# A change to a kernel

A Trainium2 kernel in raw Bass. Each change is traced through the code before it is run; then its result is given, and at the end why.

## The inputs

From the reference program:

~~~python
kernel_name = 'mk_macaron_d1_jaxref_r8_9af496'
~~~

The reference program's inputs, by name, type and shape:

~~~text
L0_attn_x: float32 [16, 256, 128]
L0_attn_W_in: float32 [256, 128]
L0_attn_conv_w: float32 [128, 1, 5]
L0_attn_conv_b: float32 [128]
L0_attn_a_param: float32 [128]
L0_attn_W_out: float32 [128, 128]
L0_attn_ln_w: float32 [128]
L0_attn_ln_b: float32 [128]
L0_ffn_router_weight: float32 [32, 128]
L0_ffn_router_bias: float32 [32]
L0_ffn_gate_w: float32 [32, 64, 128]
L0_ffn_up_w: float32 [32, 64, 128]
L0_ffn_down_w: float32 [32, 128, 64]
L0_ffn_shared_gate_w: float32 [128, 128]
L0_ffn_shared_up_w: float32 [128, 128]
L0_ffn_shared_down_w: float32 [128, 128]
~~~

## The kernel

This version passes the check below. Parts that the changes do not touch are left out, as marked.

~~~python
from contextlib import ExitStack
import concourse.bass as bass
from concourse import mybir
F32 = mybir.dt.float32
F32R = mybir.dt.float32r
ALU = mybir.AluOpType
ACT = mybir.ActivationFunctionType
AX = mybir.AxisListType
P = 128
SEQS, SEQ = 16, 256
BLK = 512
NBLK = SEQS * SEQ // BLK
TT = BLK // P
SB = BLK // SEQ
E, I = 32, 64
NPAIR = E * I // P
NT = NPAIR + 1
NG, PG = 4, E // 4
GTOP, TOP = 2, 4
SCALE = 2.5
K = 5
PADK = K // 2
EPS = 1e-5
# ... lines 24 to 36 stand in the diff
        self.engine, self.sem, self.base, self.n = engine, sem, base, 0
    def done(self, instruction):
        instruction.then_inc(self.sem, 1)
        self.n += 1
    def wait(self):
        self.engine.wait_ge(self.sem, self.base + self.n)
def macaron_kernel(nc, x, W_in, conv_w, conv_b, a_param, W_out, ln_w, ln_b, router_w, router_b,
# ... lines 44 to 46 left out
    with ExitStack() as ctx:
        def is_block(b, n):
            return isinstance(b, int) and b == n
        def sb(name, shape, dt=F32):
            return ctx.enter_context(nc.sbuf_tensor(name, shape, dt))
        def psum(name):
# ... lines 53 to 71 stand in the diff
        beat_at = sb("beat_at", [P, NG, NG])
        bias_b = sb("bias_b", [P, E])
        lnw_b = sb("lnw_b", [P, P])
# ... lines 75 to 77 left out
        cbias = sb("cbias", [P, 1])
        cbias_half = sb("cbias_half", [P, 1])
        a_raw = sb("a_raw", [P, 1])
# ... lines 81 to 87 stand in the diff
        hid_lo = [sb(f"hid_lo{n}", [P, BLK], F32R) for n in range(RING)]
        LN = (1, 2, 3, 4)
        stats = {k: sb(f"stats{k}", [P, TT, 6]) for k in LN}
# ... lines 91 to 96 left out
        xT_hi = {k: sb(f"xT_hi{k}", [P, BLK], F32R) for k in (1, 2, 4)}
        xT_lo = {k: sb(f"xT_lo{k}", [P, BLK], F32R) for k in (1, 2, 4)}
        spare_xT = [sb("xT_hi_spare", [P, BLK], F32R), sb("xT_lo_spare", [P, BLK], F32R)]
# ... lines 100 to 144 left out
        masked0 = sb("masked0", [P, TT, E])
        masked = sb("masked", [P, TT, E + TOP])
        top8 = sb("top8", [P, TT, 8])
        replaced = sb("replaced", [P, TT, E + TOP])
        chosen = sb("chosen", [P, TT, E])
# ... lines 150 to 158 stand in the diff
        dve_const = sem("dve_const")
        a_done = sem("a_done")
# ... lines 161 to 167 stand in the diff
        weighted_done = sem("weighted_done")
        hid_done = sem("hid_done")
        hid_hi_done = sem("hid_hi_done")
# ... lines 171 to 183 left out
        route = {k: sem(f"route{k}") for k in (1, 4)}
        route_transposed = {k: sem(f"route_transposed{k}") for k in (1, 4)}
        wT_done = {k: sem(f"wT_done{k}") for k in (1, 4)}
# ... lines 187 to 191 left out
        mix_val_done = sem("mix_val_done")
# ... lines 193 to 198 left out
        res_done = sem("res_done")
        x1_b_done = sem("x1_b_done")
        scaled_done = sem("scaled_done")
        x2_done = sem("x2_done")
# ... lines 203 to 209 stand in the diff
                 "conv": (10.5, 11, 11.5, 12, 12.5, 13), "y high": 13, "y low": 13,
                 "mixer out": 15, "mixer sum": 15.5, "stats 3": 16.5}
# ... lines 212 to 218 stand in the diff
                "normalise 2": 3, "transpose 2": 4, "xT high 2": 4, "xT low 2": 4, "add ln_b": 6,
                "mixer gate": 5, "tanh gate": 5, "mixer value": 6, "copy value": 6,
                "conv": (6.5, 6.5, 7, 7, 7.5, 8), "y high": 8, "y low": 8, "mixer out": 9, "mixer sum": 9.5,
                "stats 3": 9.5, "meanvar 3": 9.5, "norm 3": 9, "normalise 3": 10, "scale 3": 9, "x2": 10.5,
# ... lines 223 to 236 stand in the diff
        setup_banks = [gate_ps[0], gate_ps[1], up_ps[0], up_ps[1]]
        def setup_bank(n):
            return setup_banks[n % len(setup_banks)][:, :]
        def ffns_before(k, b):
            if k == 1:
                return 0 if is_block(b, 0) else b * 2 - 1
            return b * 2 + (1 if is_block(b, NBLK - 1) else 2)
        def first_tile(k, b):
# ... lines 245 to 256 stand in the diff
                if not is_block(b, 0):
                    sp.wait_ge(ln_normed[1], b)
                sp.dma_start(x_ln[:, :, :], x_blk[b]).then_inc(x_ln_loaded, 16)
            def load_x_res(b):
# ... lines 261 to 266 stand in the diff
            load_x_ln(0)
            sp.dma_start(raw[:, WIN_G:WOUT, :], W_in.rearrange("(n p) h -> p n h", p=P))\
              .then_inc(raw_loaded[0], 16)
            sp.dma_start(raw[:, WOUT, :], W_out).then_inc(raw_loaded[0], 16)
            sp.wait_ge(dve_const, 1)
            sp.dma_start(raw[0:E, WROUTER, :], router_w).then_inc(raw_loaded[0], 16)
            gate_v = gate_w.rearrange("e i h -> (e i) h").rearrange("(n p) h -> p n h", p=P)
            up_v = up_w.rearrange("e i h -> (e i) h").rearrange("(n p) h -> p n h", p=P)
            down_v = down_w.rearrange("e h i -> h e i")
            for q in range(4):
                for n, (tile, view) in enumerate(((gate_tile, gate_v), (up_tile, up_v))):
                    sp.dma_start(raw[:, tile(4 * q):tile(4 * q) + 4, :], view[:, 4 * q:4 * q + 4, :])\
                      .then_inc(raw_loaded[1 + 3 * q + n], 16)
                dst = raw[:, down_tile(4 * q):down_tile(4 * q) + 4, :]
                sp.dma_start(dst.rearrange("p n (e i) -> p (n e) i", e=2), down_v[:, 8 * q:8 * q + 8, :])\
                  .then_inc(raw_loaded[3 + 3 * q], 16)
                if q == 0:
                    sp.dma_start(bias_b[:, :], router_b.partition_broadcast(P)).then_inc(vec_loaded, 16)
                    sp.dma_start(lnw_b[:, :], ln_w.partition_broadcast(P)).then_inc(vec_loaded, 16)
                    sp.dma_start(lnb_b[:, :], ln_b.partition_broadcast(P)).then_inc(vec_loaded, 16)
                    sp.dma_start(taps[:, :], conv_w.rearrange("d o k -> d (o k)")).then_inc(vec_loaded, 16)
                    sp.dma_start(cbias[:, :], conv_b.unsqueeze(1)).then_inc(vec_loaded, 16)
                    sp.dma_start(a_raw[:, :], a_param.unsqueeze(1)).then_inc(vec_loaded, 16)
# ... lines 290 to 304 stand in the diff
            def hidden_low(k, b, j):
                n = first_tile(k, b) + j
                s = j % RING
                pool.wait_ge(hid_hi_done, n + 1)
                nc.gpsimd.tensor_tensor(hid_lo[s][:, :], hid[s][:, :], hid_hi[s][:, :].bitcast(F32),
                                        ALU.subtract).then_inc(hid_lo_done, 1)
            def norm_scale(k, b):
                st = Steps(pool, ln_scale[k], b * 4)
                pool.wait_ge(ln_stats[k], b * 2 + 2)
                st.done(nc.gpsimd.tensor_tensor(neg_mean[k][:, :], zeros[:, 0:TT], meanvar[k][:, :, 0],
                                                ALU.subtract))
                st.done(nc.gpsimd.tensor_tensor(var_eps[k][:, :], meanvar[k][:, :, 1], eps[:, :], ALU.add))
                st.wait()
                st.done(nc.gpsimd.tensor_tensor(rstd[k][:, :], var_eps[k][:, :], neg_half[:, :], ALU.pow))
                st.wait()
# ... lines 320 to 325 left out
            def unit(main, steps, chain=None, tail=None, prepare=None, output=None, slots=NT, **_):
                for j in range(slots):
# ... lines 328 to 343 left out
                    if j == steps.get("y low"):
                        pool.wait_ge(y_hi_done, chain + 1)
                        nc.gpsimd.tensor_tensor(y_lo[:, :], y[:, :], y_hi[:, :].bitcast(F32),
                                                ALU.subtract).then_inc(y_lo_done, 1)
                    if j == steps.get("norm 1"):
                        norm_scale(1, prepare)
                    if j < NT:
                        hidden_low(*main, j)
            const = Steps(pool, pool_const, 0)
            nc.gpsimd.memset(x3[:, 0, 0:1], 0.0).then_inc(x3_free, 16)
            const.done(nc.gpsimd.memset(zeros[:, :], 0.0))
            const.done(nc.gpsimd.memset(neg_half[:, :], -0.5))
            const.done(nc.gpsimd.memset(eps[:, :], EPS))
            const.wait()
            const.done(nc.gpsimd.affine_select(out=ident[:, :], in_=zeros[:, :], fill=1.0,
                                               compare_op=ALU.not_equal, base=0,
                                               pattern=[[-1, P]], channel_multiplier=1))
            assert const.n == 4
            norm_scale(1, 0)
# ... lines 363 to 380 stand in the diff
            unit((4, 0), {**CHAIN, **PREPARE}, chain=1, prepare=2)
            with pool.Fori(2, NBLK - 1) as i:
                unit((1, i), {**TAIL, **OUTPUT, **NEXT}, before=(4, i - 2), output=i - 2, tail=i - 1, prepare=i + 1)
                unit((4, i - 1), {**CHAIN, **PREPARE}, before=(1, i), chain=i, prepare=i + 1)
            unit((1, NBLK - 1), {**TAIL, **OUTPUT}, before=(4, NBLK - 3), output=NBLK - 3, tail=NBLK - 2)
            unit((4, NBLK - 2), BOTH, before=(1, NBLK - 1), chain=NBLK - 1, tail=NBLK - 1,
                 slots=BOTH_SLOTS)
            unit((4, NBLK - 1), {**OUTPUT, "keep x2": 9}, output=NBLK - 2, tail=NBLK - 1)
            output_add(NBLK - 1)
        @block.scalar
        def _(act):
            def weight_high(n):
                act.wait_ge(w_transposed, n + 1)
                nc.scalar.activation(wt_hi[:, 4 * n:4 * n + 4, :].rearrange("p n c -> p (n c)"),
# ... lines 395 to 405 stand in the diff
                act.wait_ge(hid_done, n + 1)
                last = n - ring_before(j)
                if not (isinstance(last, int) and last < 0):
                    act.wait_ge(down_done, last + 1)
                nc.scalar.activation(hid_hi[s][:, :], hid[s][:, :], ACT.Copy).then_inc(hid_hi_done, 1)
            def ffn_copy(k, b):
                act.wait_ge(down_done, first_tile(k, b) + NT)
                nc.scalar.activation(ffn_sb[k][:, :], down_ps[:, :], ACT.Copy).then_inc(ffn_copied[k], 1)
            def halve_ffn(b):
                act.wait_ge(ffn_transposed[4], b + 1)
                nc.scalar.activation(ffn_half[:, :, :], side_td, ACT.Copy, scale=0.5).then_inc(halved_done, 1)
            def xT_high(k, b):
                act.wait_ge(xn_transposed[k], b + 1)
                nc.scalar.activation(hi_of(k, b), side[:, :], ACT.Copy).then_inc(xT_hi_done[k], 1)
            def silu_logits(k, b):
                act.wait_ge(route[k], b * ROUTE + 2)
                nc.scalar.activation(logit_silu[:, :, :], logit[:, :, :], ACT.Silu)\
# ... lines 423 to 429 stand in the diff
                    last = nc.scalar.activation(normed[k][:, t, :], src[:, t, :], ACT.Identity,
                                                bias=shift[k][:, t:t + 1], scale=rstd[k][:, t:t + 1])
                last.then_inc(ln_normed[k], 1)
            def unit(main, steps, before=None, chain=None, tail=None, prepare=None,
                     output=None, slots=NT):
# ... lines 435 to 442 stand in the diff
                        hidden_high(*main, j - 1)
                    if j == steps.get("copy ffn 4"):
                        ffn_copy(4, output)
                    if j == steps.get("halve ffn"):
                        halve_ffn(output)
                    if j == steps.get("normalise 1"):
                        normalise(1, prepare, x_ln)
                    if j == steps.get("xT high 1"):
                        xT_high(1, prepare)
                    if j == steps.get("copy ffn 1"):
                        ffn_copy(1, chain)
                    if j == steps.get("silu logits 1"):
# ... lines 455 to 463 left out
                    if j == steps.get("copy value"):
                        act.wait_ge(mix_val_ready, chain + 1)
                        nc.scalar.activation(val_pad[:, :, PADK:PADK + SEQ],
                                             side[:, :].rearrange("p (s t) -> p s t", s=SB), ACT.Copy)\
                          .then_inc(mix_val_done, 1)
                        act.wait_ge(mix_val_done, chain + 1)
# ... lines 470 to 474 left out
                    if j == steps.get("y high"):
                        act.wait_ge(mix, chain * MIX + MIX)
                        nc.scalar.activation(y_hi[:, :], y[:, :], ACT.Copy).then_inc(y_hi_done, 1)
                    if j == steps.get("normalise 4"):
                        normalise(4, tail, x2)
                    if j == steps.get("keep x2"):
                        if not is_block(tail, 0):
                            act.wait_ge(ffn_added[4], tail)
                        nc.scalar.activation(x2_kept[:, :, :], x2[:, :, :], ACT.Copy).then_inc(x2_kept_done, 1)
                    if j == steps.get("xT high 4"):
# ... lines 485 to 492 stand in the diff
                    normalise(1, 0, x_ln)
                if n == 1:
# ... lines 495 to 497 left out
                if n == 3:
                    silu_logits(1, 0)
# ... lines 500 to 505 stand in the diff
            unit((4, 0), {**CHAIN, **PREPARE}, chain=1, prepare=2)
            with act.Fori(2, NBLK - 1) as i:
                unit((1, i), {**TAIL, **OUTPUT, **NEXT}, before=(4, i - 2), output=i - 2, tail=i - 1, prepare=i + 1)
                unit((4, i - 1), {**CHAIN, **PREPARE}, before=(1, i), chain=i, prepare=i + 1)
            unit((1, NBLK - 1), {**TAIL, **OUTPUT}, before=(4, NBLK - 3), output=NBLK - 3, tail=NBLK - 2)
            unit((4, NBLK - 2), BOTH, before=(1, NBLK - 1), chain=NBLK - 1, tail=NBLK - 1,
                 slots=BOTH_SLOTS)
            unit((4, NBLK - 1), {**OUTPUT, "keep x2": 9}, output=NBLK - 2, tail=NBLK - 1,
                 slots=NT + 1)
            ffn_copy(4, NBLK - 1)
            halve_ffn(NBLK - 1)
        @block.vector
        def _(dve):
            V = nc.vector
            def weight_low(n):
                dve.wait_ge(w_hi_done, n + 1)
                V.tensor_tensor(wt_lo[:, 4 * n:4 * n + 4, :].rearrange("p n c -> p (n c)"), setup_bank(n),
                                wt_hi[:, 4 * n:4 * n + 4, :].rearrange("p n c -> p (n c)").bitcast(F32),
# ... lines 524 to 546 stand in the diff
                    last = V.bn_stats(stats[k][:, t, :], src[:, t, :])
                last.then_inc(ln_stats[k], 1)
            def norm_meanvar(k, b):
                dve.wait_ge(ln_stats[k], b * 2 + 1)
                V.memset(hold[:, :], 0.0)
                for t in range(TT):
                    last = V.bn_aggr(meanvar[k][:, t, :], stats[k][:, t, :])
                last.then_inc(ln_stats[k], 1)
            def xT_low(k, b):
                dve.wait_ge(xT_hi_done[k], b + 1)
                V.tensor_tensor(lo_of(k, b), side[:, :], hi_of(k, b).bitcast(F32), ALU.subtract)\
                 .then_inc(xT_lo_done[k], 1)
            def route_logits(k, b, st):
                dve.wait_ge(logits_ready[k], b + 1)
                st.done(V.tensor_scalar(tiny[:, :, :], side_te, -1e-9, 1e-8, ALU.is_ge, ALU.mult))
                st.wait()
                st.done(V.tensor_tensor(logit[:, :, :], tiny[:, :, :], side_te, ALU.add))
                st.wait()
                st.done(V.reciprocal(logit_inv[:, :, :], logit[:, :, :]))
                st.wait()
            def route_part(k, b, st, part):
                if part == 0:
                    dve.wait_ge(logit_silu_done[k], b + 1)
                    st.wait()
                    st.done(V.tensor_tensor(score[:, :, :], logit_silu[:, :, :], logit_inv[:, :, :], ALU.mult))
                    st.wait()
                    st.done(V.tensor_tensor(biased[:, :, :], score[:, :, :],
                                            bias_b[:, :].unsqueeze(1).broadcast_to([P, TT, E]), ALU.add))
                if part == 1:
                    st.wait()
# ... lines 577 to 579 left out
                    st.wait()
# ... lines 581 to 583 left out
                if part == 2:
                    st.wait()
# ... lines 586 to 588 left out
                    st.wait()
                    st.done(V.tensor_tensor(lo1b[:, :, :], lo2[:, :, 0:1], lo2[:, :, 1:2], ALU.max))
                if part == 3:
                    st.wait()
                    st.done(V.tensor_tensor(lo1[:, :, :], lo1a[:, :, :], lo1b[:, :, :], ALU.max))
                    st.wait()
                    st.done(V.tensor_tensor(gsum[:, :, :].rearrange("p t g -> p (t g)").unsqueeze(2),
                                            hi1[:, :, :], lo1[:, :, :], ALU.add))
                if part == 4:
                    st.wait()
                    for t in range(TT):
                        last = V.tensor_tensor(gdiff[:, t, :].rearrange("p (g h) -> p g h", g=NG),
# ... lines 601 to 603 left out
                    st.wait()
# ... lines 605 to 607 left out
                if part == 5:
                    st.wait()
                    st.done(V.tensor_reduce(grank[:, :], beats[:, :, :], AX.X, ALU.add))
                    st.wait()
                    st.done(V.tensor_scalar(gmask[:, :], grank[:, :], float(GTOP), None, ALU.is_lt))
                if part == 6:
                    st.wait()
# ... lines 615 to 617 left out
                    st.wait()
                    st.done(V.tensor_scalar(masked[:, :, 0:E], masked0[:, :, :], 0.0, None, ALU.add))
                if part == 7:
                    st.wait()
                    V.memset(hold[:, :], 0.0)
                    for t in range(TT):
                        last = V.max(top8[:, t, :], masked[:, t, 0:E])
                    st.done(last)
                if part == 8:
                    st.wait()
                    st.done(V.memset(top8[:, :, TOP:8], FAR))
                    st.wait()
                    V.memset(hold[:, :], 0.0)
                    for t in range(TT):
                        last = V.match_replace(replaced[:, t, :], top8[:, t, :], masked[:, t, :], GONE)
                    st.done(last)
                if part == 9:
                    st.wait()
                    st.done(V.scalar_tensor_tensor(chosen[:, :, :], replaced[:, :, 0:E], (FAR + GONE) / 2,
                                                   score[:, :, :], ALU.is_lt, ALU.mult))
                    st.wait()
                    st.done(V.tensor_reduce(wsum[:, :], chosen[:, :, :], AX.X, ALU.add))
                    st.wait()
                    st.done(V.tensor_scalar(wsum_e[:, :], wsum[:, :], 1e-20, None, ALU.add))
                if part == 10:
# ... lines 643 to 656 stand in the diff
                if t == 1:
                    dve.wait_ge(first_tap_done, i + 1)
                else:
                    st.wait()
                st.done(V.scalar_tensor_tensor(conv[t % 2][:, :, :], src, taps_half[:, t:t + 1],
                                               conv[(t + 1) % 2][:, :, :], ALU.mult, ALU.add))
            def gate_value(i, st):
                dve.wait_ge(mix_gate_done, i + 1)
                st.wait()
                st.done(V.scalar_tensor_tensor(gated[:, :].rearrange("p (s t) -> p s t", s=SB),
                                               gate_t[:, :].rearrange("p (s t) -> p s t", s=SB), 1.0,
                                               conv[(K - 1) % 2][:, :, :], ALU.add, ALU.mult))
            def recur(i, st):
                st.wait()
# ... lines 671 to 674 left out
            def beside(at, steps, st1, st4, mx, chain, tail, prepare, output):
                if at == steps.get("xT low 2"):
                    xT_low(2, chain)
                if at == steps.get("mixer sum"):
                    dve.wait_ge(mix_out_ready, chain + 1)
                    V.tensor_tensor(res[:, :, :], side_td, normed[2][:, :, :], ALU.add).then_inc(res_done, 1)
                if at == steps.get("stats 3"):
                    dve.wait_ge(res_done, chain + 1)
                    norm_stats(3, res)
                if at == steps.get("normalise 3"):
                    dve.wait_ge(ln_scale[3], tail * 4 + 4)
                    for t in range(TT):
                        last = V.tensor_scalar(normed[3][:, t, :], res[:, t, :], rstd[3][:, t:t + 1],
                                               shift[3][:, t:t + 1], ALU.mult, ALU.add)
                    last.then_inc(ln_normed[3], 1)
# ... lines 690 to 728 left out
                if at == steps.get("stats 1"):
                    dve.wait_ge(x_ln_loaded, prepare * 16 + 16)
                    norm_stats(1, x_ln)
                for k, b in ((1, prepare), (2, chain), (3, chain if tail is None else tail), (4, tail)):
                    if at == steps.get(f"meanvar {k}"):
                        norm_meanvar(k, b)
            def unit(main, steps, chain=None, tail=None, prepare=None, output=None, slots=NT, **_):
                st1 = Steps(dve, route[1], prepare * ROUTE) if "route 1" in steps else None
# ... lines 737 to 743 stand in the diff
                        hidden_tile(*main, j)
                    beside(j + 0.5, steps, st1, st4, mx, chain, tail, prepare, output)
            const = Steps(dve, dve_const, 0)
            const.done(V.memset(raw[:, WROUTER, :], 0.0))
# ... lines 748 to 754 stand in the diff
            first = Steps(dve, route[1], 0)
            for n in range(4):
                if n == 3:
                    route_logits(1, 0, first)
                weight_low(n)
# ... lines 760 to 766 stand in the diff
                route_part(1, 0, first, part)
            dve.wait_ge(x_ln_loaded, 32)
            norm_stats(1, x_ln)
            norm_meanvar(1, 1)
            const.done(V.tensor_scalar(taps_half[:, :], taps[:, :], 0.5, None, ALU.mult))
            const.done(V.tensor_scalar(cbias_half[:, :], cbias[:, :], 0.5, None, ALU.mult))
            dve.wait_ge(a_done, 1)
            const.wait()
            const.done(V.tensor_scalar(decay[:, :], ones[:, :], a_tanh[:, 0:1], None, ALU.mult))
            const.wait()
            const.done(V.memset(decay[:, :].rearrange("p (s t) -> p s t", s=SB)[:, :, 0:1], 0.0))
            const.wait()
# ... lines 779 to 784 left out
            unit((1, NBLK - 1), {**TAIL, **OUTPUT}, before=(4, NBLK - 3), output=NBLK - 3, tail=NBLK - 2)
            unit((4, NBLK - 2), BOTH, before=(1, NBLK - 1), chain=NBLK - 1, tail=NBLK - 1,
                 slots=BOTH_SLOTS)
            unit((4, NBLK - 1), {**OUTPUT, "keep x2": 9}, output=NBLK - 2, tail=NBLK - 1)
        @block.tensor
        def _(pe):
            def product(dst, w, moving_hi, moving_lo, w_lo, start, stop):
                nc.tensor.matmul(dst, w, moving_hi, start=start, stop=False)
                nc.tensor.matmul(dst, w, moving_lo, start=False, stop=False)
                return nc.tensor.matmul(dst, w_lo, moving_hi, start=False, stop=stop)
            def weights(n):
                pe.wait_ge(raw_loaded[n], {0: 48, NBATCH - 1: 48}.get(n, 16))
                if n >= len(setup_banks):
                    pe.wait_ge(w_lo_done, n - len(setup_banks) + 1)
                for t in range(4):
                    if 4 * n + t <= down_tile(NPAIR):
                        last = nc.tensor.transpose(setup_bank(n)[:, t * P:(t + 1) * P], raw[:, 4 * n + t, :],
                                                   ident[:, :])
                    else:
# ... lines 804 to 831 stand in the diff
                n = first_tile(k, b) + j
                s = j % RING
                w = down_tile(j)
                if j == 0:
                    if k == 4:
                        if is_block(b, NBLK - 1):
# ... lines 838 to 840 left out
                    elif not is_block(b, 0):
                        if is_block(b, 1):
# ... lines 843 to 849 left out
                nc.tensor.matmul(down_ps[:, :], wt_hi[:, w, :], hid_lo[s][:, :], start=False,
                                 stop=(j == NT - 1)).then_inc(down_done, 1)
            def transpose4(src, done):
                for t in range(TT):
                    last = nc.tensor.transpose(side[:, t * P:(t + 1) * P], src(t), ident[:, :])
                last.then_inc(done, 1)
# ... lines 856 to 861 left out
            def router(k, b):
                pe.wait_ge(xT_lo_done[k], b + 1)
                w_hi, w_lo = wt_hi[:, WROUTER, 0:E], wt_lo[:, WROUTER, 0:E]
                for t in range(TT):
                    rows = slice(t * P, (t + 1) * P)
                    x_hi, x_lo = hi_of(k, b)[:, rows], lo_of(k, b)[:, rows]
                    nc.tensor.matmul(side_te[:, t, :], x_hi, w_hi, start=True, stop=False)
                    nc.tensor.matmul(side_te[:, t, :], x_hi, w_lo, start=False, stop=False)
                    last = nc.tensor.matmul(side_te[:, t, :], x_lo, w_hi, start=False, stop=True)
# ... lines 871 to 877 stand in the diff
                    nc.tensor.matmul(side[:, rows], y_hi[:, rows], wt_hi[:, WOUT, :], start=True, stop=False)
                    nc.tensor.matmul(side[:, rows], y_hi[:, rows], wt_lo[:, WOUT, :], start=False, stop=False)
                    last = nc.tensor.matmul(side[:, rows], y_lo[:, rows], wt_hi[:, WOUT, :],
                                            start=False, stop=True)
                last.then_inc(mix_out_ready, 1)
            def unit(main, steps, free, before=None, chain=None, tail=None, prepare=None,
                     output=None, slots=NT):
                pe.wait_ge(xT_lo_done[main[0]], main[1] + 1)
# ... lines 886 to 900 stand in the diff
                        mixer_out(chain)
                    if j == steps.get("transpose ffn 4"):
                        pe.wait_ge(*free["transpose ffn 4"])
                        transpose_ffn(4, output)
                    if j == steps.get("transpose 4"):
                        pe.wait_ge(*free["transpose 4"])
# ... lines 907 to 909 left out
                    if j == steps.get("transpose 1"):
                        pe.wait_ge(*free["transpose 1"])
# ... lines 912 to 914 left out
                    if j == steps.get("transpose ffn 1"):
                        pe.wait_ge(*free["transpose ffn 1"])
# ... lines 917 to 920 left out
                    if j == steps.get("mixer gate"):
                        pe.wait_ge(xT_lo_done[2], chain + 1)
                        product(side[:, :], wt_hi[:, WIN_G, :], xT_hi[2][:, :], xT_lo[2][:, :], wt_lo[:, WIN_G, :],
                                True, True).then_inc(mix_gate_ready, 1)
                    if j == steps.get("mixer value"):
                        pe.wait_ge(mix_gate_done, chain + 1)
# ... lines 927 to 936 stand in the diff
            weights(1)
            transpose_norm(1, 0)
            weights(2)
            pe.wait_ge(w_lo_done, 1)
            router(1, 0)
# ... lines 942 to 948 stand in the diff
                                "transpose 4": (res_done, 1)},
                 before=(1, 0), chain=0, tail=0, prepare=2, slots=BOTH_SLOTS)
            unit((4, 0), {**CHAIN, **PREPARE}, free_second(1), chain=1, prepare=2)
            with pe.Fori(2, NBLK - 1) as i:
                unit((1, i), {**TAIL, **OUTPUT, **NEXT}, free_first(i), before=(4, i - 2), output=i - 2,
                     tail=i - 1, prepare=i + 1)
                unit((4, i - 1), {**CHAIN, **PREPARE}, free_second(i), before=(1, i), chain=i, prepare=i + 1)
            unit((1, NBLK - 1), {**TAIL, **OUTPUT}, free_first(NBLK - 1), before=(4, NBLK - 3), output=NBLK - 3,
                 tail=NBLK - 2)
            unit((4, NBLK - 2), BOTH, {"transpose ffn 1": (wT_done[4], NBLK - 1), "mixer out": (mix_val_done, NBLK),
                                       "transpose 4": (res_done, NBLK)},
                 before=(1, NBLK - 1), chain=NBLK - 1, tail=NBLK - 1, slots=BOTH_SLOTS)
            unit((4, NBLK - 1), {**OUTPUT, "keep x2": 9}, {"transpose ffn 4": (wT_done[4], NBLK)},
                 output=NBLK - 2, tail=NBLK - 1, slots=NT + LAG)
            pe.wait_ge(halved_done, NBLK - 1)
# ... lines 964 to 982 left out
~~~

## The check

Each version is built for the chip and then run in the instruction-level simulator with its race detector on. The run must end, and the outputs must be finite and agree with the reference within bounds. A version can fail by a data race, a semaphore race, a deadlock, NaN or inf, wrong values, a read of memory that it has not written, or a refusal by the build. The simulator fills memory that was never written with NaN and refuses most reads of bytes that still belong to an earlier tile.

## Change 1, to the kernel above

~~~diff
--- before.py
+++ after.py
@@ -24,13 +24,20 @@
 FAR, GONE = -2.0e38, -3.0e38
 LAG = 3
 RING = 3
+BANKS = 3
 NBATCH = 14
+def pair_tile(q):
+    return 4 + 12 * (q // 4) + q % 4
+SHARED = 52
 def gate_tile(j):
-    return 4 + 12 * (j // 4) + j % 4 if j < NPAIR else 52
+    return pair_tile(j - 1) if j else SHARED
 def up_tile(j):
-    return gate_tile(j) + (4 if j < NPAIR else 1)
+    return gate_tile(j) + (4 if j else 1)
 def down_tile(j):
-    return gate_tile(j) + (8 if j < NPAIR else 2)
+    return gate_tile(j) + (8 if j else 2)
+CHUNKS = ((0, 2), (2, 6), (6, 11), (11, 16))
+def chunk_of(q):
+    return next(c for c, (lo, hi) in enumerate(CHUNKS) if lo <= q < hi)
 WIN_G, WIN_V, WOUT, WROUTER = 0, 1, 2, 3
 class Steps:
     def __init__(self, engine, sem, base):
@@ -53,19 +60,19 @@
             return ctx.enter_context(nc.psum_tensor(name, [P, BLK], F32))
         def sem(name):
             return ctx.enter_context(nc.semaphore(name))
-        gate_ps = [psum("gate_ps0"), psum("gate_ps1")]
-        up_ps = [psum("up_ps0"), psum("up_ps1")]
-        wb_ps = [psum("wb_ps0"), psum("wb_ps1")]
+        gate_ps = [psum(f"gate_ps{n}") for n in range(BANKS)]
+        up_ps = [psum(f"up_ps{n}") for n in range(BANKS)]
         down_ps = psum("down_ps")
         side = psum("side")
         side_td = side[:, :].rearrange("p (t d) -> p t d", t=TT)
         side_te = side_td[:, :, 0:E]
-        raw = sb("raw", [P, NBATCH * 4, P])
+        raw = sb("raw", [P, NPAIR * 4, P])
+        wb = raw[:, :, :].rearrange("p (q c) d -> p q (c d)", q=NPAIR)
+        wT_hbm = nc.dram_tensor("wT_hbm", [E, BLK], F32, kind="Internal").ap()
         wt_hi = sb("wt_hi", [P, NBATCH * 4, P], F32R)
         wt_lo = sb("wt_lo", [P, NBATCH * 4, P], F32R)
         ident = sb("ident", [P, P])
         zeros = sb("zeros", [P, P])
-        pick = sb("pick", [P, NPAIR, P], F32R)
         neg_half = sb("neg_half", [P, TT])
         eps = sb("eps", [P, TT])
         hold = sb("hold", [P, 1])
@@ -81,7 +88,7 @@
         a_tanh = sb("a_tanh", [P, 1])
         ones = sb("ones", [P, BLK])
         decay = sb("decay", [P, BLK])
-        silu_sb = [sb("silu_sb0", [P, BLK]), sb("silu_sb1", [P, BLK])]
+        silu_sb = sb("silu_sb", [P, BLK])
         weighted = [sb("weighted0", [P, BLK]), sb("weighted1", [P, BLK])]
         hid = [sb(f"hid{n}", [P, BLK]) for n in range(RING)]
         hid_hi = [sb(f"hid_hi{n}", [P, BLK], F32R) for n in range(RING)]
@@ -150,9 +157,8 @@
         wsum = sb("wsum", [P, TT])
         wsum_e = sb("wsum_e", [P, TT])
         winv = sb("winv", [P, TT])
-        weight = sb("weight", [P, TT, E])
-        w_tok = sb("w_tok", [P, TT, P], F32R)
-        wT = {k: sb(f"wT{k}", [P, BLK], F32R) for k in (1, 4)}
+        w_tok = sb("w_tok", [P, E, TT])
+        wT = {k: sb(f"wT{k}", [P, P]) for k in (1, 4)}
         raw_loaded = [sem(f"raw_loaded{n}") for n in range(NBATCH)]
         vec_loaded = sem("vec_loaded")
         pool_const = sem("pool_const")
@@ -161,7 +167,8 @@
         w_transposed = sem("w_transposed")
         w_hi_done = sem("w_hi_done")
         w_lo_done = sem("w_lo_done")
-        wb_ready = sem("wb_ready")
+        wT_stored = sem("wT_stored")
+        wb_loaded = [sem(f"wb_loaded{c}") for c in range(len(CHUNKS))]
         gate_ready = sem("gate_ready")
         up_ready = sem("up_ready")
         silu_done = sem("silu_done")
@@ -203,7 +210,8 @@
         x2_kept_done = sem("x2_kept_done")
         x3_free = sem("x3_free")
         PREPARE = {"transpose 1": 1, "xT high 1": 1, "xT low 1": 1.5, "router 1": 2, "logits 1": 2.5,
-                   "silu logits 1": 3, "route 1": (4.5, 5, 5.5, 6, 6.5, 8.5, 9, 9.5, 13.5, 14, 14.5)}
+                   "silu logits 1": 3, "route 1": (4.5, 5, 5.5, 6, 6.5, 8, 8.5, 9, 9.5, 12.5, 13.5),
+                   "weights 1": 14}
         CHAIN = {"copy ffn 1": 2, "transpose ffn 1": 3, "add ffn 1": 3.5, "stats 2": 4, "meanvar 2": 4,
                  "norm 2": 4, "normalise 2": 5, "add ln_b": 9, "transpose 2": 7, "xT high 2": 7,
                  "xT low 2": 7.5, "mixer gate": 9, "tanh gate": 9, "mixer value": 10, "copy value": 10,
@@ -212,7 +220,7 @@
         TAIL = {"meanvar 3": 0, "norm 3": 0, "normalise 3": 1.5, "scale 3": 2, "x2": 3, "stats 4": 3.5,
                 "meanvar 4": 4, "norm 4": 4, "normalise 4": 5, "keep x2": 9, "transpose 4": 7,
                 "xT high 4": 7, "xT low 4": 7.5, "router 4": 9, "logits 4": 9.5, "silu logits 4": 10,
-                "route 4": (10.5, 11, 11.5, 12, 12.5, 13, 13.5, 14, 14.5, 15, 15.5)}
+                "route 4": (10.5, 11, 11.5, 11.5, 12, 12.5, 13, 13.5, 14, 14.5, 14.5), "weights 4": 15}
         OUTPUT = {"copy ffn 4": 2, "transpose ffn 4": 3, "halve ffn": 3, "add ffn 4": 6}
         NEXT = {"stats 1": 8, "meanvar 1": 8.5, "norm 1": 10, "normalise 1": 12}
         BOTH = {"copy ffn 1": 1, "transpose ffn 1": 2, "add ffn 1": 2, "stats 2": 2, "meanvar 2": 2, "norm 2": 2,
@@ -223,14 +231,14 @@
                 "stats 4": 10.5, "meanvar 4": 10.5, "norm 4": 10, "normalise 4": 12,
                 "transpose 4": 13, "xT high 4": 13, "xT low 4": 13, "router 4": 13,
                 "logits 4": 13, "silu logits 4": 13,
-                "route 4": (13.5, 13.5, 14, 14.5, 15, 15.5, 15.5, 16.5, 16.5, 16.5, 16.5)}
+                "route 4": (13.5, 13.5, 14, 14.5, 15, 15.5, 15.5, 16.5, 16.5, 16.5, 16.5), "weights 4": 17}
         FIRST = {"norm 1": 0, "normalise 1": 0, "transpose 1": 3, "xT high 1": 3, "xT low 1": 3.5, "router 1": 5,
                  "logits 1": 5.5, "silu logits 1": 6,
-                 "route 1": (6.5, 7, 8, 8.5, 9, 9.5, 10, 10.5, 11, 12, 13)}
+                 "route 1": (6.5, 7, 8, 8.5, 9, 9.5, 10, 10.5, 11, 12, 13), "weights 1": 14}
         BOTH_SLOTS = NT + LAG
         AFTER_BOTH = {"stats 1": 5, "meanvar 1": 5.5, "norm 1": 7, "normalise 1": 7}
         PARTS = 11
-        ROUTE = 32
+        ROUTE = 30
         LOGITS_READ = 2
         MIX = K + 1
         block = ctx.enter_context(nc.Block())
@@ -245,12 +253,12 @@
             return ffns_before(k, b) * NT
         def first_pair(k, b):
             return ffns_before(k, b) * NPAIR
-        def start_parity(k, b):
-            if k == 1:
-                return 0 if is_block(b, 0) else NT % 2
-            return NT % 2 if is_block(b, NBLK - 1) else 0
+        def is_first(k, b):
+            return k == 1 and is_block(b, 0)
         def ring_before(j):
             return RING if j >= RING else j + NT - max(m for m in range(NT) if m % RING == j)
+        def bank_before(j):
+            return BANKS if j >= BANKS else j + NT - max(m for m in range(NT) if m % BANKS == j)
         @block.sync
         def _(sp):
             def load_x_ln(b):
@@ -261,6 +269,22 @@
                 if not is_block(b, 0):
                     sp.wait_ge(ffn_added[1], b)
                 sp.dma_start(x_res[:, :, :], x_blk[b]).then_inc(x_res_loaded, 16)
+            def broadcast_weights(k, b):
+                sp.wait_ge(wT_done[k], b + 1)
+                if is_first(k, b):
+                    sp.wait_ge(w_transposed, NBATCH)
+                else:
+                    for loaded in wb_loaded:
+                        sp.wait_ge(loaded, ffns_before(k, b) * 32)
+                sp.dma_start(wT_hbm.rearrange("e (t p) -> (e t) p", t=TT), wT[k][:, :]).then_inc(wT_stored, 16)
+                sp.wait_ge(wT_stored, ffns_before(k, b) * 16 + 16)
+                for c, (lo, hi) in enumerate(CHUNKS):
+                    if not is_first(k, b):
+                        sp.wait_ge(weighted_done, first_pair(k, b) - NPAIR + hi)
+                    for half in range(2):
+                        rows = wT_hbm.rearrange("(q h) t -> h q t", h=2)[half, lo:hi, :]
+                        sp.dma_start(wb[half * I:half * I + I, lo:hi, :], rows.partition_broadcast(I))\
+                          .then_inc(wb_loaded[c], 16)
             def store(b):
                 sp.wait_ge(ffn_added[4], b + 1)
                 sp.dma_start(out_blk[b], x3[:, :, :]).then_inc(x3_free, 16)
@@ -290,15 +314,24 @@
             for n, w in enumerate((sh_gate, sh_up, sh_down)):
                 sp.dma_start(raw[:, 52 + n, :], w).then_inc(raw_loaded[NBATCH - 1], 16)
             load_x_res(0)
+            broadcast_weights(1, 0)
             load_x_ln(2)
+            broadcast_weights(1, 1)
             load_x_res(1)
-            with sp.Fori(2, NBLK - 1) as i:
+            broadcast_weights(4, 0)
+            broadcast_weights(1, 2)
+            for i in range(2, NBLK - 1):
                 load_x_res(i)
                 load_x_ln(i + 1)
                 store(i - 2)
+                broadcast_weights(4, i - 1)
+                broadcast_weights(1, i + 1)
             load_x_res(NBLK - 1)
-            for b in range(NBLK - 3, NBLK):
-                store(b)
+            store(NBLK - 3)
+            broadcast_weights(4, NBLK - 2)
+            broadcast_weights(4, NBLK - 1)
+            store(NBLK - 2)
+            store(NBLK - 1)
             sp.wait_ge(x3_free, 16 + 16 * NBLK)
         @block.gpsimd
         def _(pool):
@@ -363,18 +396,7 @@
             const.done(nc.gpsimd.affine_select(
                 out=beat_at[:, :, :], in_=zeros[:, 0:NG * NG].rearrange("p (g h) -> p g h", g=NG),
                 fill=1e-37, compare_op=ALU.is_gt, base=0, pattern=[[1, NG], [-1, NG]], channel_multiplier=0))
-            spread = [[-2, NPAIR], [-1, 2], [0, I]]
-            as_rows = lambda t: t[:, :, :].rearrange("p n (e i) -> p n e i", e=2)
-            const.done(nc.gpsimd.affine_select(out=as_rows(pick),
-                                               in_=zeros[:, :].rearrange("p (e i) -> p e i", e=2).unsqueeze(1)
-                                               .broadcast_to([P, NPAIR, 2, I]), fill=1.0,
-                                               compare_op=ALU.not_equal, base=0,
-                                               pattern=spread, channel_multiplier=1))
-            const.wait()
-            const.done(nc.gpsimd.affine_select(out=as_rows(pick), in_=as_rows(pick).bitcast(F32), fill=1.0,
-                                               compare_op=ALU.not_equal, base=-E,
-                                               pattern=spread, channel_multiplier=1))
-            assert const.n == 7
+            assert const.n == 5
             pool.wait_ge(vec_loaded, 16 * 6)
             unit((1, 0), FIRST, prepare=1)
             unit((1, 1), {**BOTH, **AFTER_BOTH}, before=(1, 0), chain=0, tail=0, prepare=2, slots=BOTH_SLOTS)
@@ -395,11 +417,12 @@
                                      setup_bank(n), ACT.Copy).then_inc(w_hi_done, 1)
             def silu_tile(k, b, j):
                 n = first_tile(k, b) + j
-                s = (start_parity(k, b) + j) % 2
+                s = j % BANKS
                 act.wait_ge(gate_ready, n + 1)
-                if not (isinstance(n, int) and n < 2):
-                    act.wait_ge(hid_done, n - 1)
-                nc.scalar.activation(silu_sb[s][:, :], gate_ps[s][:, :], ACT.Silu).then_inc(silu_done, 1)
+                if j == 0 and not is_first(k, b):
+                    act.wait_ge(hid_done, n - NT + 1)
+                nc.scalar.activation(gate_ps[s][:, :] if j else silu_sb[:, :], gate_ps[s][:, :], ACT.Silu)\
+                  .then_inc(silu_done, 1)
             def hidden_high(k, b, j):
                 n = first_tile(k, b) + j
                 s = j % RING
@@ -423,7 +446,9 @@
                   .then_inc(logit_silu_done[k], 1)
             def wT_copy(k, b):
                 act.wait_ge(route_transposed[k], b + 1)
-                nc.scalar.activation(wT[k][:, :], side[:, :], ACT.Copy).then_inc(wT_done[k], 1)
+                if not is_first(k, b):
+                    act.wait_ge(wT_stored, ffns_before(k, b) * 16)
+                nc.scalar.activation(wT[k][:, :], side[:, 0:P], ACT.Copy).then_inc(wT_done[k], 1)
             def normalise(k, b, src):
                 act.wait_ge(ln_scale[k], b * 4 + 4)
                 for t in range(TT):
@@ -435,8 +460,6 @@
                 for j in range(slots):
                     if j < NT:
                         silu_tile(*main, j)
-                    if j == 0:
-                        wT_copy(*main)
                     if j == 0 and before is not None:
                         hidden_high(*before, NT - 1)
                     if 0 < j <= NT:
@@ -485,8 +508,12 @@
                         xT_high(4, tail)
                     if j == steps.get("silu logits 4"):
                         silu_logits(4, tail)
+                    if j == steps.get("weights 1"):
+                        wT_copy(1, prepare)
+                    if j == steps.get("weights 4"):
+                        wT_copy(4, tail)
             act.wait_ge(pool_const, 1)
-            nc.scalar.activation(silu_sb[0][:, 0:1], zeros[:, 0:1], ACT.Silu)
+            nc.scalar.activation(silu_sb[:, 0:1], zeros[:, 0:1], ACT.Silu)
             for n in range(NBATCH):
                 weight_high(n)
                 if n == 0:
@@ -500,6 +527,7 @@
                 if n == 6:
                     act.wait_ge(vec_loaded, 16 * 6)
                     nc.scalar.activation(a_tanh[:, :], a_raw[:, :], ACT.Tanh).then_inc(a_done, 1)
+            wT_copy(1, 0)
             unit((1, 0), FIRST, prepare=1)
             unit((1, 1), {**BOTH, **AFTER_BOTH, "keep x2": 15}, before=(1, 0), chain=0, tail=0, prepare=2,
                  slots=BOTH_SLOTS)
@@ -524,23 +552,22 @@
                                 ALU.subtract).then_inc(w_lo_done, 1)
             def weigh_tile(k, b, j):
                 n = first_tile(k, b) + j
-                s = (start_parity(k, b) + j) % 2
                 dve.wait_ge(silu_done, n + 1)
-                dve.wait_ge(wb_ready, first_pair(k, b) + j + 1)
-                V.tensor_tensor(weighted[s][:, :], silu_sb[s][:, :], wb_ps[j % 2][:, :], ALU.mult)\
+                dve.wait_ge(wb_loaded[chunk_of(j - 1)], ffns_before(k, b) * 32 + 32)
+                V.tensor_tensor(weighted[j % 2][:, :], gate_ps[j % BANKS][:, :], wb[:, j - 1, :], ALU.mult)\
                  .then_inc(weighted_done, 1)
             def hidden_tile(k, b, j):
                 n = first_tile(k, b) + j
-                s = (start_parity(k, b) + j) % 2
+                s = j % BANKS
                 dve.wait_ge(up_ready, n + 1)
-                if j < NPAIR:
-                    dve.wait_ge(weighted_done, first_pair(k, b) + j + 1)
+                if j:
+                    dve.wait_ge(weighted_done, first_pair(k, b) + j)
                 else:
                     dve.wait_ge(silu_done, n + 1)
                 last = n - ring_before(j)
                 if not (isinstance(last, int) and last < 0):
                     dve.wait_ge(hid_lo_done, last + 1)
-                factor = weighted[s] if j < NPAIR else silu_sb[s]
+                factor = weighted[j % 2] if j else silu_sb
                 V.tensor_tensor(hid[j % RING][:, :], factor[:, :], up_ps[s][:, :], ALU.mult).then_inc(hid_done, 1)
             def norm_stats(k, src):
                 for t in range(TT):
@@ -643,14 +670,9 @@
                     st.wait()
                     st.done(V.reciprocal(winv[:, :], wsum_e[:, :]))
                     st.wait()
-                    st.done(V.scalar_tensor_tensor(weight[:, :, :], chosen[:, :, :], SCALE,
+                    st.done(V.scalar_tensor_tensor(w_tok[:, :, :].rearrange("p e t -> p t e"), chosen[:, :, :], SCALE,
                                                    winv[:, :].unsqueeze(2).broadcast_to([P, TT, E]),
                                                    ALU.mult, ALU.mult))
-                    st.wait()
-                    st.done(V.tensor_copy(w_tok[:, :, 0:E], weight[:, :, :]))
-                    st.wait()
-                    st.done(V.tensor_tensor(w_tok[:, :, E:2 * E], weight[:, :, :], w_tok[:, :, 0:E].bitcast(F32),
-                                            ALU.subtract))
                     assert st.n == ROUTE
             def conv_tap(i, st, t):
                 src = val_pad[:, :, t:t + SEQ]
@@ -737,7 +759,7 @@
                 st4 = Steps(dve, route[4], tail * ROUTE) if "route 4" in steps else None
                 mx = Steps(dve, mix, chain * MIX) if "conv" in steps else None
                 for j in range(slots):
-                    if j < NPAIR:
+                    if 0 < j < NT:
                         weigh_tile(*main, j)
                     beside(j, steps, st1, st4, mx, chain, tail, prepare, output)
                     if j < NT:
@@ -748,7 +770,6 @@
             const.done(V.memset(val_pad[:, :, :], 0.0))
             const.done(V.memset(masked[:, :, :], FAR))
             const.done(V.memset(ones[:, :], 1.0))
-            const.done(V.memset(w_tok[:, :, :].bitcast(F32), 0.0))
             dve.wait_ge(x_ln_loaded, 16)
             norm_stats(1, x_ln)
             norm_meanvar(1, 0)
@@ -760,7 +781,7 @@
                 if n == 1:
                     xT_low(1, 0)
             dve.wait_ge(vec_loaded, 16 * 6)
-            dve.wait_ge(pool_const, 7)
+            dve.wait_ge(pool_const, 5)
             for part in range(PARTS):
                 for n in range(4 + 2 * part, min(6 + 2 * part, NBATCH)):
                     weight_low(n)
@@ -804,28 +825,24 @@
                         last = nc.tensor.transpose(setup_bank(n)[:, t * P:(t + 1) * P], raw[:, WROUTER, :],
                                                    ident[:, :])
                 last.then_inc(w_transposed, 1)
-            def spread_weights(k, b, j):
-                r = first_pair(k, b) + j
-                if not (isinstance(r, int) and r < 2):
-                    pe.wait_ge(weighted_done, r - 1)
-                nc.tensor.matmul(wb_ps[j % 2][:, :], pick[:, j, :], wT[k][:, :], start=True, stop=True)\
-                  .then_inc(wb_ready, 1)
+            def bank_free(k, b, j):
+                before = j - bank_before(j)
+                if before == 0:
+                    pe.wait_ge(silu_done, first_tile(k, b) + 1)
+                elif before > 0:
+                    pe.wait_ge(weighted_done, first_pair(k, b) + before)
+                elif not is_first(k, b):
+                    pe.wait_ge(weighted_done, first_pair(k, b) - NPAIR + before + NT)
             def up_tiles(k, b, j):
                 n = first_tile(k, b) + j
-                s = (start_parity(k, b) + j) % 2
-                late = not (isinstance(n, int) and n < 2)
-                if late:
-                    pe.wait_ge(silu_done, n - 1)
+                s = j % BANKS
                 g, u = gate_tile(j), up_tile(j)
+                bank_free(k, b, j)
                 product(gate_ps[s][:, :], wt_hi[:, g, :], hi_of(k, b), lo_of(k, b), wt_lo[:, g, :],
                         True, True).then_inc(gate_ready, 1)
-                if j == 1:
-                    pe.wait_ge(wT_done[k], b + 1)
-                    spread_weights(k, b, 0)
-                if 0 < j < NPAIR:
-                    spread_weights(k, b, j)
-                if late:
-                    pe.wait_ge(hid_done, n - 1)
+                last = n - bank_before(j)
+                if not (isinstance(last, int) and last < 0):
+                    pe.wait_ge(hid_done, last + 1)
                 product(up_ps[s][:, :], wt_hi[:, u, :], hi_of(k, b), lo_of(k, b), wt_lo[:, u, :],
                         True, True).then_inc(up_ready, 1)
             def down(k, b, j):
@@ -871,7 +888,8 @@
                 last.then_inc(logits_ready[k], 1)
             def transpose_route(k, b):
                 pe.wait_ge(route[k], b * ROUTE + ROUTE)
-                transpose4(lambda t: w_tok[:, t, :].bitcast(F32), route_transposed[k])
+                nc.tensor.transpose(side[:, 0:P], w_tok[:, :, :].rearrange("p e t -> p (e t)"), ident[:, :])\
+                  .then_inc(route_transposed[k], 1)
             def mixer_out(b):
                 for t in range(TT):
                     rows = slice(t * P, (t + 1) * P)
@@ -886,15 +904,17 @@
                 for j in range(slots):
                     if j < NT:
                         up_tiles(*main, j)
-                    if j == 0:
-                        if "weights" in free:
-                            pe.wait_ge(*free["weights"])
-                        transpose_route(*main)
                     if j < LAG and before is not None:
                         for last in (((0, 1), (2,), ()) if slots > NT else ((0,), (1,), (2,)))[j]:
                             down(*before, NT - LAG + last)
                     if LAG <= j < NT + LAG:
                         down(*main, j - LAG)
+                    if j == steps.get("weights 1"):
+                        if "weights 1" in free:
+                            pe.wait_ge(*free["weights 1"])
+                        transpose_route(1, prepare)
+                    if j == steps.get("weights 4"):
+                        transpose_route(4, tail)
                     if j == steps.get("mixer out"):
                         pe.wait_ge(*free["mixer out"])
                         pe.wait_ge(y_lo_done, chain + 1)
@@ -927,10 +947,11 @@
                         product(side[:, :], wt_hi[:, WIN_V, :], xT_hi[2][:, :], xT_lo[2][:, :], wt_lo[:, WIN_V, :],
                                 True, True).then_inc(mix_val_ready, 1)
             def free_first(i):
-                return {"weights": (res_done, i), "transpose ffn 4": (wT_done[1], i + 1),
+                return {"transpose ffn 4": (res_done, i),
                         "transpose 4": (halved_done, i - 1)}
             def free_second(i):
-                return {"mixer out": (mix_val_done, i + 1), "transpose 1": (wT_done[4], i),
+                return {"weights 1": (mix_val_done, i + 1), "mixer out": (wT_done[1], i + 2),
+                        "transpose 1": (wT_done[4], i),
                         "transpose ffn 1": (route[1], (i + 1) * ROUTE + LOGITS_READ)}
             pe.wait_ge(pool_const, 4)
             weights(0)
@@ -942,7 +963,7 @@
             weights(3)
             for n in range(4, NBATCH):
                 weights(n)
-            pe.wait_ge(pool_const, 7)
+            transpose_route(1, 0)
             pe.wait_ge(w_lo_done, NBATCH)
             unit((1, 0), FIRST, {"transpose 1": (wT_done[1], 1)}, prepare=1)
             unit((1, 1), {**BOTH, **AFTER_BOTH}, {"transpose ffn 1": (wT_done[1], 2), "mixer out": (mix_val_done, 1),
~~~

### Trace

1. The hunks in order.
- Constants: BANKS=3. `gate_tile`, `up_tile` and `down_tile` are renumbered, with the shared expert at j=0. `pair_tile`, SHARED=52 and CHUNKS are new.
- Allocation: three gate and three up PSUM banks; `wb_ps` and `pick` go; `raw` grows to 64 tiles with a view `wb`; DRAM `wT_hbm` is new.
- `silu_sb` becomes single, `weight` goes, `w_tok` is [P,E,TT] and `wT` is [P,P].
- Semaphores: `wb_ready` goes; `wT_stored` and `wb_loaded` arrive.
- Schedules: "weights 1/4" steps, ROUTE=30.
- Helpers: `is_first`, `bank_before`.
- sync: `broadcast_weights`, with an unrolled loop.
- gpsimd: `pick` built no more, const.n 5.
- scalar: silu in place in PSUM, `wT_copy` moved.
- vector: `weigh_tile`/`hidden_tile` reindexed, route tail shortened, one memset gone.
- tensor: `bank_free`, `transpose_route`, and the tables of `side` waits.

2. PSUM space. 3+3+1+1 = 8 banks, exactly the 8 there are. SBUF: `raw` gains 4 KiB per partition while `pick` alone gives back 8 KiB, so the total shrinks.

3. Gate banks. `bank_before` for j=0,1,2 gives 2, 2, 5, so `before` is -2, -1, -3, meaning tiles 15, 16, 14 of the previous FFN. The wait `first_pair - NPAIR + before + NT` gives fp-1, fp, fp-2, which are the weighted counts of those tiles. For j=3 `before` is 0, and `silu_done` first_tile+1 covers the shared tile's only read of `gate_ps[0]`. For j=4, fp+1 covers tile 1. The up banks wait `hid_done` last+1. In unit (1,0) there is no earlier tile, and `pe.wait_ge(w_lo_done, NBATCH)` frees the setup banks. These counts agree.

4. Operands. `weigh_tile` reads `gate_ps` (PSUM) and `wb` (SBUF), one PSUM input, which is legal. ScalarE writes fp32 to PSUM in place, also legal. `silu_sb` is rewritten only after `hid_done` n-NT+1, the previous shared tile's read.

5. Weight path. `w_tok` as (e t) transposes to rows e*4+t, and "e (t p) -> (e t) p" stores 128 rows of 128. Row e=2q+half goes to partitions half*64 onward, which matches the (e i) order of gate rows. FFN numbers are 0 for (1,0), 1 for (1,1), 2 for (4,0), 3 for (1,2), 4 for (4,1), up to 13 for (1,7), 14 for (4,6), 15 for (4,7). The sync queue issues the broadcasts in that order. Overwriting chunk c waits for `weighted_done` up to `hi` of the previous FFN. `wT_hbm` is rewritten only after every `wb_loaded` reached f*32. The orders are real completions.

6. Could the sync queue deadlock? `broadcast_weights(4, 1)` follows `store(0)`, which needs `ffn_added[4]` at 1, given in unit (1,2) at slot 6; the weights come at slot 15. `load_x_res(7)` needs `ffn_added[1]` at 7, given in unit (4,5). At the end `store(6)` follows `broadcast_weights(4, 7)`, whose weights come in unit (4,6) at slot 17. No cycle appears.

7. `side`. In unit (4,i-1), the value copy at slot 10 gives mix_val_done i+1, the weights transpose runs at 14, and mixer out at 15 waits wT_done[1] i+2 (prepare=i+1). Unit (1,i) then waits res_done i before transpose ffn 4. Unit (4,6) waits wT_done[4] 7, and unit (4,7) waits 8. All match. ROUTE falls by the two removed increments, 32 to 30.

8. Who else calls the renumbered functions? The sync loader, an unchanged line, has `raw[:, tile(4 * q):tile(4 * q) + 4, :]` with `tile` being `gate_tile` or `up_tile`, and `dst = raw[:, down_tile(4 * q):down_tile(4 * q) + 4, :]`. Was it adapted? The hunk offsets settle this: the `-261` hunk brings the shift to +24 lines, and the next hunk, at 290, becomes 314, also +24. Nothing between changed.

9. By hand, q=0: `gate_tile(0)` = SHARED = 52, so gate goes to 52..55. `up_tile(0)` = 53, so up goes to 53..56. `down_tile(0)` = 54, so down goes to 54..57. Before the change these were 4..7, 8..11, 12..15. Now the three transfers overlap on tiles 53 to 55. They are issued one after another with increments of `raw_loaded[1]`, `[2]`, `[3]` and no `sp.wait_ge` between. The Trainium skill's page on DMA bandwidth and descriptors says two DMAs on one queue are not ordered; only a wait on the completion semaphore orders them. So two writes to `raw[:, 53:56, :]` are unordered on every schedule. Index 57 still lies inside the 64 tiles, so bounds do not stop it.

10. q=1: `gate_tile(4)` = `pair_tile(3)` = 7, giving 7..10; up 11..14; down 15..18. q=2: `pair_tile(7)` = 19, giving 19..22. Tiles 4, 5 and 6 are written by no load. `weights(1)` waits `raw_loaded[1]` and transposes `raw[:, 4..7, :]`: three unwritten tiles, and tile 7, whose load increments `raw_loaded[4]`, on which this batch does not wait. That is an uninitialised read and a further race. The final shared loads to 52..54 also overlap the q=0 loads without a wait.

11. A second leftover: `if 4 * n + t <= down_tile(NPAIR)`. `down_tile(16)` was 54 and is now 43+8 = 51. At n=13 tiles 52, 53 and 54 therefore take the else branch and transpose `raw[:, WROUTER, :]`, so the shared expert would receive router weights. That alone would give wrong values.

12. Weighing. The new banks, broadcasts and `side` handoffs hold, but the unchanged loader and `weights` still assume the old numbering. The overlapping load writes are certain and come earliest: gate and up of q=0 are issued back to back near the start, before the tensor engine passes its wait for batch 1. The unwritten tiles 4 to 6 come next, then NaN, then wrong shared weights. The forecast is a data race between the setup DMAs on `raw`, with the unwritten read as the main alternative.

Verdict before the run: it fails with a data race (chance of passing: 2 in 100).

### Result

The version failed with a data race.

~~~text
RaceCondition: Single-core race (core 0)
WRITE(raw) without proper synchronization with prior op WRITE(raw) that updates raw_loaded1 to 16, but this WRITE only waited on raw_loaded1 >= 0. Both are SDMA packets (numbered per (queue, engine) ring, over the whole run, in the order their producers registered them): prior is packets on HWDGE queue of SP (qSPDynamicHW) engines 0,1,2,3,4,5,6,7,8,9,10,11,12,13,14,15 (#4 on engine 0); current is packets on HWDGE queue of SP (qSPDynamicHW) engines 0,1,2,3,4,5,6,7,8,9,10,11,12,13,14,15 (#5 on engine 0): same ring (engine 0), but no packet from #4 up to (not including) #5 carries DMB or WB, and  [cut]
Prior Instruction I-57 :  SP DMACopy out=[dt.float32@raw_set+6656:[[8192, 128], [128, 4], [1, 128]]] in=[dt.float32@in_L0_ffn_gate_w_set:[[128, 128], [16384, 4], [1, 128]]] queue=qSPDynamicHW mode=Copy oob_is_err=True cce_op=AluOpType.bypass single_packet=False ant_dge_precooked=True  update:S[raw_loaded1]+=16
Current Instruction I-58 :  SP DMACopy out=[dt.float32@raw_set+6784:[[8192, 128], [128, 4], [1, 128]]] in=[dt.float32@in_L0_ffn_up_w_set:[[128, 128], [16384, 4], [1, 128]]] queue=qSPDynamicHW mode=Copy oob_is_err=True cce_op=AluOpType.bypass single_packet=False ant_dge_precooked=True  update:S[raw_loaded2]+=16
~~~

## Trying a fix

Step 9 found this race. I-57 and I-58 write `raw` at 6656 = 52 * 128 and 6784 = 53 * 128, hence `gate_tile(0)` and `up_tile(0)`. A repair needs `4 * q + 1` in all three load addresses, and step 11's bound at `down_tile(0)`; this keeps the new numbering.

~~~diff
--- before.py
+++ after.py
@@ -300,7 +300,7 @@
             for q in range(4):
                 for n, (tile, view) in enumerate(((gate_tile, gate_v), (up_tile, up_v))):
-                    sp.dma_start(raw[:, tile(4 * q):tile(4 * q) + 4, :], view[:, 4 * q:4 * q + 4, :])\
+                    sp.dma_start(raw[:, tile(4 * q + 1):tile(4 * q + 1) + 4, :], view[:, 4 * q:4 * q + 4, :])\
                       .then_inc(raw_loaded[1 + 3 * q + n], 16)
-                dst = raw[:, down_tile(4 * q):down_tile(4 * q) + 4, :]
+                dst = raw[:, down_tile(4 * q + 1):down_tile(4 * q + 1) + 4, :]
                 sp.dma_start(dst.rearrange("p n (e i) -> p (n e) i", e=2), down_v[:, 8 * q:8 * q + 8, :])\
                   .then_inc(raw_loaded[3 + 3 * q], 16)
@@ -819,5 +819,5 @@
                     pe.wait_ge(w_lo_done, n - len(setup_banks) + 1)
                 for t in range(4):
-                    if 4 * n + t <= down_tile(NPAIR):
+                    if 4 * n + t <= down_tile(0):
                         last = nc.tensor.transpose(setup_bank(n)[:, t * P:(t + 1) * P], raw[:, 4 * n + t, :],
                                                    ident[:, :])
~~~

The loads now start at tiles 4, 8 and 12 plus 12q, so they are disjoint, fill 4 to 51, and match the batch that each semaphore guards. Tiles 52 to 54 are transposed as the shared weights. No count or space total changes. The remaining risk is a fault that the setup race hid, in the new broadcasts, in the `side` handoffs or in left-out lines; the printed counts agree, so a pass is likelier. Chance of passing: 80 in 100.

The patched version passed the check.

The pass confirms the cause and, for this check, the broadcasts, counts and `side` handoffs that the forecast still held open; the patched version was not run on a chip. The patch cures the fault by separating the destinations. It adds no wait and gives up no part of the change. The bound `down_tile(0)` was not tested alone, so the run does not prove that hunk by itself.

## Why change 1 failed

What decides the case is that a write after an earlier write is not ordered within one ring, and nothing is ordered across engines. The Trainium skill's page on DMA bandwidth and descriptors leaves the completion semaphore as the ordering. Before the change these lines needed no wait: `gate_tile(0)`, `up_tile(0)` and `down_tile(0)` were 4, 8 and 12, so the destinations were disjoint.

A chip would be harmed too: besides the unordered writes, tiles 4, 5 and 6 receive no load before the tensor engine transposes them (not run).

The trace in hindsight. Steps 8 and 9 decided it. Step 9 has one false count: "the three transfers overlap on tiles 53 to 55". All three share only 54 and 55; gate and up share 53 to 55, and down and up share 54 to 56. The pair it names is nevertheless the reported one. Step 11's 51 for `down_tile(16)` recounts correctly. The result settles which fault is met first. The unwritten tiles of step 10 and the router weights of step 11 were not seen in a run of their own; the patched version has neither. Step 8 inferred soundly from the hunk offsets that the printed loader lines were left unchanged.

To carry over. When a change renumbers an index function, evaluate it by hand at every unchanged call site, loaders and bound tests included, and compare the resulting ranges for overlap and for gaps.
